# A change to a kernel

A Trainium2 kernel in raw Bass. Each change is traced through the code before it is run; then its result is given, and at the end why.

## The inputs

The reference program's inputs, by name, type and shape:

~~~text
x: float32 [4, 512, 512]
ctx_1024: float32 [4, 512, 256]
L0_xattn_in_proj_w: float32 [512, 256]
L0_xattn_conv_w: float32 [512, 4]
L0_xattn_conv_b: float32 [512]
L0_xattn_x_proj_w: float32 [48, 512]
L0_xattn_dt_proj_w: float32 [512, 16]
L0_xattn_dt_proj_b: float32 [512]
L0_xattn_A_log: float32 [512, 16]
L0_xattn_D: float32 [512]
L0_ffn_norm_w: float32 [512]
L0_ffn_gate_w: float32 [32, 512]
L0_ffn_w13: float32 [32, 512, 512]
L0_ffn_w2: float32 [32, 256, 512]
L0_ffn_shared_gate_w: float32 [512, 256]
L0_ffn_shared_up_w: float32 [512, 256]
L0_ffn_shared_down_w: float32 [256, 512]
L1_xattn_in_proj_w: float32 [512, 256]
L1_xattn_conv_w: float32 [512, 1, 4]
L1_xattn_conv_b: float32 [512]
L1_xattn_x_proj_w: float32 [48, 512]
L1_xattn_dt_proj_w: float32 [512, 16]
L1_xattn_dt_proj_b: float32 [512]
L1_xattn_A_log: float32 [512, 16]
L1_xattn_D: float32 [512]
L1_ffn_Wg: float32 [512, 8]
L1_ffn_bg: float32 [8]
L1_ffn_Wgate: float32 [6, 512, 256]
L1_ffn_bgate: float32 [6, 256]
L1_ffn_Wup: float32 [6, 512, 256]
L1_ffn_bup: float32 [6, 256]
L1_ffn_Wdown: float32 [6, 256, 512]
L1_ffn_bdown: float32 [6, 512]
L1_ffn_Ws_up: float32 [512, 512]
L1_ffn_bs_up: float32 [512]
L1_ffn_Ws_down: float32 [512, 512]
L1_ffn_bs_down: float32 [512]
L2_xattn_Wq: float32 [128, 256]
L2_xattn_bq: float32 [128]
L2_xattn_Wk: float32 [128, 256]
L2_xattn_bk: float32 [128]
L2_ffn_router_w: float32 [64, 512]
L2_ffn_w_gate: float32 [64, 512, 192]
L2_ffn_w_up: float32 [64, 512, 192]
L2_ffn_w_down: float32 [64, 192, 512]
L3_xattn_Wq: float32 [512, 2048]
L3_xattn_Wk: float32 [256, 2048]
L3_xattn_Wv: float32 [256, 2048]
L3_xattn_Wo: float32 [2048, 512]
L3_xattn_gq: float32 [128]
L3_xattn_gk: float32 [128]
L3_ffn_weight1: bfloat16 [1408, 512]
L3_ffn_weight2: bfloat16 [1408, 512]
L3_ffn_weight3: bfloat16 [512, 1408]
~~~

## The kernel

This version passes the check below. Parts that the changes do not touch are left out, as marked.

~~~python
from contextlib import ExitStack
import concourse.bass as bass
from concourse import mybir
F32 = mybir.dt.float32
BF16 = mybir.dt.bfloat16
I32 = mybir.dt.int32
U32 = mybir.dt.uint32
ACT = mybir.ActivationFunctionType
ALU = mybir.AluOpType
AX = mybir.AxisListType
P = 128
B = 4
L = 512
D = 512
T = B * L
NT = T // P
LT = L // P
KD = D // P
DC = 256
KC = DC // P
NS = 16
DR = 16
LN_EPS = 1e-5
EXP_FLOOR = -87.33654
ds = bass.ds
# ... lines 26 to 31 left out
    def sb(self, name, shape, dt=F32):
        return self.ctx.enter_context(self.nc.sbuf_tensor(f"{self.name}_{name}", shape, dt))
    def ps(self, name, shape, dt=F32):
        return self.ctx.enter_context(self.nc.psum_tensor(f"{self.name}_{name}", shape, dt))
    def sem(self, name):
        s = self.ctx.enter_context(self.nc.semaphore(f"{self.name}_{name}"))
        self.sems.append(s)
        return s
# ... lines 40 to 51 left out
class Own:
    def __init__(self, eng, sem):
        self.eng, self.sem, self.base, self.n = eng, sem, 0, 0
    def turn(self, i, per):
        self.start, self.per = self.base + self.n, per
        self.base, self.n = self.start + i * per, 0
    def turns_over(self, count):
        assert self.n == self.per, (self.n, self.per)
        self.base, self.n = self.start + count * self.per, 0
    def step(self, ins):
        ins.then_inc(self.sem, 1)
        self.n += 1
    def settle(self):
        self.eng.wait_ge(self.sem, self.base + self.n + 1)
    def link(self, ins):
        self.step(ins)
        self.settle()
def take_wait(eng, sem):
    eng.sem_inc(sem, 1)
def channels_first(ap):
    return ap.rearrange("(k p) n -> p k n", p=P)
def layer_norm(nc, g, name, zT=None, rms_weight=None, z_dram=None, router=None, keep_stats=None):
    with Stage(nc, name) as st:
# ... lines 75 to 82 left out
        own_dve = st.sem("own_dve")
        own_act = st.sem("own_act")
# ... lines 85 to 96 left out
        with st.block() as block:
            @block.sync
            def _(sp):
                if rms:
                    sp.dma_start(w_sb[:], rms_weight.rearrange("(a n) -> a n", a=1).broadcast_to([P, D])).then_inc(consts_in, 16)
# ... lines 102 to 157 left out
            def _(act):
                act.wait_ge(own_dve, 3)
                act.wait_ge(var_ready, 2)
                act.activation(std[:], mv[:, :, 1], ACT.Sqrt, bias=eps[:, 0:1]).then_inc(std_ready, 1)
                if rms:
                    act.wait_ge(var_ready, 3)
                    act.wait_ge(std_ready, 2)
                    act.activation(std2[:], std2[:], ACT.Sqrt, bias=eps[:, 1:2]).then_inc(std_ready, 1)
                if zT is None:
                    return
                with act.Fori(0, NT // 2) as i:
                    for s in range(2):
                        act.wait_ge(turned[s], i + 2)
                        if router:
                            router.wait_for_reader(act, i, s)
                            act.activation(zTs[:, s, :], psT[:, s, :], ACT.Copy).then_inc(router.zTs_ready, 1)
                        act.activation(zT[:, :, ds((i * 2 + s) * P, P)],
                                       psT[:, s, :].rearrange("p (k n) -> p k n", k=KD), ACT.Copy).then_inc(taken[s], 1)
# ... lines 176 to 178 left out
            def _(pe):
                if zT is None:
                    return
                with pe.Fori(0, NT // 2) as i:
                    for s in range(2):
                        pe.wait_ge(z_ready, i * 2 + s + 2)
                        pe.wait_ge(taken[s], i + 1)
                        for k in range(KD):
                            last = pe.transpose(psT[:, s, k * P:(k + 1) * P], z[:, s, k * P:(k + 1) * P], g.ident[:])
# ... lines 188 to 194 left out
class Router:
# ... lines 196 to 221 left out
        self.before = st.sb("before", [P, E])
# ... lines 223 to 241 left out
    def prepare(self, dve, own):
        dve.wait_ge(self.iotas, 4)
        own.step(dve.tensor_copy(self.iota[:], self.iota_i[:]))
        own.step(dve.tensor_copy(self.tok[:], self.row_i[:]))
        own.step(dve.tensor_copy(self.dump[:], self.dump_i[:]))
# ... lines 247 to 261 left out
    def exponentials(self, act, i, s):
        act.wait_ge(self.clamped, i * 2 + s + 2)
        act.activation(self.e_all[:, s, :], self.logits[:, s, :], ACT.Exp,
                       accum_out=self.z_sum[:, s:s + 1]).then_inc(self.exps_done, 1)
        act.activation(self.e_best[:, s, :], self.best[:, s, :], ACT.Exp).then_inc(self.exps_done, 1)
    def choose(self, dve, own, i, s):
# ... lines 268 to 272 left out
        take_wait(dve, self.tick)
        own.link(dve.max(top, lg))
        own.link(dve.tensor_scalar(lg, lg, top[:, 0:1], EXP_FLOOR, ALU.subtract, ALU.max))
        take_wait(dve, self.tick)
        dve.max(top, lg).then_inc(self.clamped, 1)
        dve.wait_ge(self.clamped, n + 2)
        take_wait(dve, self.tick)
        own.link(dve.max_index(self.which[:, s, :], top, lg))
        own.link(dve.tensor_copy(self.small[:, s, 0, :], self.which[:, s, :]))
        own.link(dve.tensor_tensor(self.onehot[:, s, :, :], self.iota[:].unsqueeze(1).broadcast_to([P, K, E]),
                                   v(0).unsqueeze(2).broadcast_to([P, K, E]), ALU.is_equal))
        dve.tensor_reduce(self.mask[:, s, :], self.onehot[:, s, :, :].rearrange("p k e -> p e k"), AX.X, ALU.add).then_inc(self.mask_ready, 1)
        dve.wait_ge(self.mask_ready, n + 2)
        dve.wait_ge(self.counted, n + 2)
        own.step(dve.tensor_tensor(self.before[:], self.before[:], self.mask[:, s, :], ALU.add))
        own.link(dve.tensor_tensor(self.masked[:, s, :, :], self.onehot[:, s, :, :],
                                   self.psC[:, s, 0:E].unsqueeze(1).broadcast_to([P, K, E]), ALU.mult))
        own.link(dve.tensor_reduce(v(1), self.masked[:, s, :, :], AX.X, ALU.add))
        own.step(dve.tensor_scalar(v(2), v(1), float(C - 1), None, ALU.min))
        own.step(dve.tensor_scalar(v(3), v(1), float(C), None, ALU.is_ge))
        own.link(dve.scalar_tensor_tensor(v(4), v(0), float(C), v(1), ALU.mult, ALU.add))
        own.step(dve.scalar_tensor_tensor(g.slot_of[:, ds(n, 1), 0:K].rearrange("p a k -> p (a k)"), v(0), float(C), v(2), ALU.mult, ALU.add))
        own.link(dve.tensor_tensor(v(5), self.dump[:, s, :], v(4), ALU.subtract))
        own.link(dve.tensor_tensor(v(5), v(5), v(3), ALU.mult))
        dve.wait_ge(self.slots_used, i * 2 + 1)
        own.step(dve.tensor_copy(self.tok_i[:, s:s + 1], self.tok[:]))
        own.link(dve.tensor_tensor(self.slot_i[:, s, :], v(4), v(5), ALU.add))
        dve.tensor_scalar(self.tok[:], self.tok[:], float(P), None, ALU.add).then_inc(self.slots_ready, 1)
        dve.wait_ge(self.exps_done, 2 * n + 2 + 1)
        own.link(dve.reciprocal(self.small[:, s, 6, 0:1], self.z_sum[:, s:s + 1]))
        own.link(dve.tensor_scalar(v(5), self.e_best[:, s, 0:K], self.small[:, s, 6, 0:1], None, ALU.mult))
        own.link(dve.tensor_reduce(self.small[:, s, 6, 1:2], v(5), AX.X, ALU.add))
        own.link(dve.tensor_scalar(self.small[:, s, 6, 1:2], self.small[:, s, 6, 1:2], self.eps, None, ALU.add))
        own.link(dve.reciprocal(self.small[:, s, 6, 2:3], self.small[:, s, 6, 1:2]))
        own.link(dve.tensor_scalar(v(5), v(5), self.small[:, s, 6, 2:3], None, ALU.mult))
        w = g.weight_of[:, ds(n, 1), 0:K].rearrange("p a k -> p (a k)")
        if self.keep_overflow:
            own.step(dve.tensor_copy(w, v(5)))
        else:
            own.link(dve.tensor_scalar(v(3), v(3), -1.0, 1.0, ALU.mult, ALU.add))
            own.step(dve.tensor_tensor(w, v(5), v(3), ALU.mult))
    def scatter(self, pool):
        g, E, K, C = self.g, self.E, self.K, self.C
        pool.iota(self.iota_i[:], [[1, E]], base=0, channel_multiplier=0).then_inc(self.iotas, 1)
        pool.iota(self.row_i[:], [[0, 1]], base=0, channel_multiplier=1).then_inc(self.iotas, 1)
        pool.iota(self.dump_i[:], [[P, 2 * K]], base=E * C, channel_multiplier=1).then_inc(self.iotas, 1)
        table = g.slot_token[0:E * C + 2 * K * P]
        pool.dma_start(table.rearrange("(p n) a -> p (n a)", p=P), g.zeros_i[:, 0:E * C // P + 2 * K]).then_inc(self.table_zeroed, 16)
        pool.wait_ge(self.table_zeroed, 16)
        with pool.Fori(0, NT // 2) as i:
            for s in range(2):
                pool.wait_ge(self.slots_ready, i * 2 + s + 2)
                take_wait(pool, self.pool_tick)
                for k in range(K):
                    pool.indirect_dma_start(table, bass.IndirectOffsetOnAxis(ap=self.slot_i[:, s, k:k + 1], axis=0),
                                            self.tok_i[:, s:s + 1], None).then_inc(self.scattered[s], 16)
                pool.wait_ge(self.scattered[s], 16 * K * (i + 1))
# ... lines 330 to 362 stand in the diff
        convolved = st.sem("convolved")
        u_ready = st.sem("u_ready")
# ... lines 365 to 544 stand in the diff
                    for j in range(4):
                        pool.wait_ge(scanned[j % 2], i * 2 + j // 2 + 2)
                        pool.tensor_tensor(h[:, j, :, :], h[:, j, :, :], bc[:, j, 1, :].unsqueeze(1).broadcast_to([P, ET, L]),
                                           ALU.mult).then_inc(weighted[j], 1)
def experts_wide(nc, g, name, E, C, F, w13, w2):
    CT, FT = C // P, F // P
    with Stage(nc, name) as st:
        idx = st.sb("idx", [P, 2, CT], I32)
        wa = st.sb("wa", [P, 2, KD, 2 * F])
        wb = st.sb("wb", [P, 2, FT, D])
        xg = st.sb("xg", [P, 2, CT, D])
        xgT = st.sb("xgT", [P, 2, KD, C])
        act_g = st.sb("act_g", [P, 2, C])
        hT = st.sb("hT", [P, FT, C])
        out = st.sb("out", [P, 2, CT, D])
        psT = st.ps("psT", [P, 2, C])
        psG = st.ps("psG", [P, 2 * FT, C])
        psO = st.ps("psO", [P, 2, D])
        own_act = st.sem("own_act")
        idx_in = st.sems_of("idx_in", 2)
        w_in = st.sems_of("w_in", 2)
        gathered = [g.pool_sem(f"{name}_gathered{i}") for i in range(2)]
        pool_tick = st.sem("pool_tick")
        turned = st.sem("turned")
        xgT_ready = st.sem("xgT_ready")
        gated = st.sem("gated")
# ... lines 571 to 577 left out
        with st.block() as block:
            @block.sync
            def _(sp):
                def load(e, s):
                    sp.dma_start(idx[:, s, :], table[:, ds(e, 1), :].rearrange("p a j -> p (a j)")).then_inc(idx_in[s], 16)
                    sp.dma_start(wa[:, s, :, :], w13[ds(e, 1), :, :].rearrange("e (k p) n -> p (e k) n", p=P)).then_inc(w_in[s], 16)
                    sp.dma_start(wb[:, s, :, :], w2[ds(e, 1), :, :].rearrange("e (k p) n -> p (e k) n", p=P)).then_inc(w_in[s], 16)
                def store(e, s, done):
                    sp.wait_ge(out_ready, done * CT + 1)
# ... lines 587 to 600 left out
            def _(pool):
                with pool.Fori(0, E // 2) as i:
                    for s in range(2):
                        pool.wait_ge(idx_in[s], i * 16 + 16 + 1)
                        pool.wait_ge(turned, i * 8 + 1)
                        take_wait(pool, pool_tick)
# ... lines 607 to 609 left out
            def turns(eng, first, body):
                first(0, 0)
                with eng.Fori(0, E // 2 - 1) as i:
# ... lines 613 to 617 left out
            def _(pe):
                def turn(e, s):
                    pe.wait_ge(gathered[s], (e + 2 - s) * 8 * CT)
                    for k in range(KD):
                        pe.wait_ge(xgT_ready, e * KD + (k if k else 1))
                        for j in range(CT):
                            last = pe.transpose(psT[:, k % 2, j * P:(j + 1) * P], xg[:, s, j, k * P:(k + 1) * P], g.ident[:])
                        last.then_inc(turned, 1)
                def body(e, s, more):
                    pe.wait_ge(w_in[s], (e + 2 - s) * 16 + 1)
# ... lines 628 to 636 left out
                    if more:
                        turn(e + 1, 1 - s)
# ... lines 639 to 645 left out
                turns(pe, turn, body)
            @block.scalar
            def _(act):
                def take(e, s):
                    for k in range(KD):
                        act.wait_ge(turned, e * KD + k + 2)
                        act.activation(xgT[:, s, k, :], psT[:, k % 2, :], ACT.Copy).then_inc(xgT_ready, 1)
                def body(e, s, more):
                    for f in range(FT):
                        act.wait_ge(gated, e * 2 * FT + 2 * f + 2)
                        act.wait_ge(h_ready, e * FT + 1)
                        act.activation(act_g[:, f, :], psG[:, f, :], ACT.Silu).then_inc(silu_done, 1)
                    if more:
# ... lines 659 to 661 left out
            def _(dve):
                def body(e, s, more):
# ... lines 664 to 673 left out
class Gather:
# ... lines 675 to 682 left out
    def rows_of_tiles(self, pool):
        K, idx = self.K, self.idx
        with pool.Fori(0, NT // 2) as i:
            for s in range(2):
# ... lines 687 to 689 left out
                take_wait(pool, self.pool_tick)
# ... lines 691 to 703 left out
def combine(nc, g, name, slots, K):
    with Stage(nc, name) as st:
        gather = Gather(g, st, K, slots)
        own_dve = st.sem("own_dve")
# ... lines 708 to 720 left out
def experts_narrow(nc, g, name, E, C, F, w_gate, w_up, w_down):
    FH, R = F // 2, 4
    with Stage(nc, name) as st:
# ... lines 724 to 737 left out
        w_in = st.sems_of("w_in", R)
# ... lines 739 to 764 left out
        with st.block() as block:
            @block.sync
            def _(sp):
                def load(i, s):
                    e = i * R + s
                    sp.dma_start(idx[:, s, :], table[:, ds(e, 1), :].rearrange("p e a -> p (e a)")).then_inc(idx_in[s], 16)
                    sp.dma_start(wa[:, s, :, 0:F], w_gate[ds(e, 1), :, :].rearrange("e (k p) n -> p (e k) n", p=P)).then_inc(w_in[s], 16)
                    sp.dma_start(wa[:, s, :, F:2 * F], w_up[ds(e, 1), :, :].rearrange("e (k p) n -> p (e k) n", p=P)).then_inc(w_in[s], 16)
                    sp.dma_start(wb[:, s, :, :], w_down[ds(e, 1), :, :].rearrange("e (k p) n -> p (e k) n", p=FH)).then_inc(w_in[s], 16)
# ... lines 774 to 790 left out
            def _(pool):
                def body(i, s):
# ... lines 793 to 795 left out
                    take_wait(pool, pool_tick)
# ... lines 797 to 800 left out
            def _(pe):
# ... lines 802 to 817 left out
                def body(i, s):
                    e = i * R + s
                    pe.wait_ge(w_in[s], i * 48 + 48 + 1)
# ... lines 821 to 839 left out
            def _(act):
                def take_rows(i, s):
# ... lines 842 to 845 left out
                    act.activation(xgT[:, s % 2, :, :].rearrange("p k n -> p (k n)"), psT[:, s % 2, :], ACT.Copy).then_inc(xgT_ready, 1)
                def body(i, s):
# ... lines 848 to 850 left out
                    act.activation(act_g[:], psG[:, s % 2, 0:F], ACT.Silu).then_inc(silu_done, 1)
# ... lines 852 to 874 left out
def combine_and_shared_expert(nc, g, name, slots, K, zT, F, w_gate, w_up, w_down):
    FT, G = F // P, 512
    GT = G // P
    with Stage(nc, name) as st:
# ... lines 879 to 887 left out
        own_dve = st.sem("own_dve")
        w_in = st.sem("w_in")
# ... lines 890 to 893 left out
        added = st.sem("added")
        with st.block() as block:
            @block.sync
            def _(sp):
                for dst, src in ((wg, w_gate), (wu, w_up), (wd, w_down)):
                    sp.dma_start(dst[:], channels_first(src)).then_inc(w_in, 16)
# ... lines 900 to 903 left out
            def _(pe):
                pe.wait_ge(w_in, 49)
                with pe.Fori(0, T // G) as i:
# ... lines 907 to 914 left out
                    for j in range(GT):
                        pe.wait_ge(added, (i * GT + j - 1 if j else i * GT) + 1)
# ... lines 917 to 921 left out
            def _(act):
                with act.Fori(0, T // G) as i:
                    for f in range(FT):
                        act.wait_ge(gated, i * 2 * FT + 2 * f + 2)
                        act.wait_ge(h_ready, i * FT + 1)
                        act.activation(act_g[:, f, :], psG[:, 0, f, :], ACT.Silu).then_inc(silu_done, 1)
            @block.vector
            def _(dve):
                own = Own(dve, own_dve)
                with dve.Fori(0, T // G) as i:
# ... lines 932 to 943 left out
                    for j in range(GT):
                        dve.wait_ge(down, i * GT + j + 2)
                        x_tile = g.x[:, ds(i * GT + j, 1), :].rearrange("p a n -> p (a n)")
                        dve.tensor_tensor(x_tile, x_tile, psO[:, j % 2, :], ALU.add).then_inc(added, 1)
                own.turns_over(T // G)
class SoftRouter:
    def __init__(self, g, E, n, gateT, bias):
        self.g, self.E, self.n, self.gateT, self.bias = g, E, n, gateT, bias
# ... lines 952 to 955 left out
        self.bias_sb = st.sb("bias", [P, E])
# ... lines 957 to 975 left out
    def load(self, sp):
        sp.dma_start(self.wg[:], self.gateT).then_inc(self.router_in, 16)
        sp.dma_start(self.bias_sb[:], self.bias.rearrange("(a n) -> a n", a=1).broadcast_to([P, self.E])).then_inc(self.router_in, 16)
# ... lines 979 to 994 left out
    def exponentials(self, act, i, s):
        act.wait_ge(self.clamped, i * 2 + s + 2)
        act.activation(self.e_all[:, s, :], self.logits[:, s, :], ACT.Exp).then_inc(self.exps_done, 1)
    def choose(self, dve, own, i, s):
# ... lines 999 to 1002 left out
        take_wait(dve, self.tick)
        own.link(dve.max(top, lg))
        take_wait(dve, self.tick)
# ... lines 1006 to 1010 left out
        dve.tensor_scalar(lg, lg, top[:, 0:1], None, ALU.subtract).then_inc(self.clamped, 1)
# ... lines 1012 to 1019 left out
    def scatter(self, pool):
        pool.iota(self.iota_i[:], [[1, self.E]], base=0, channel_multiplier=0).then_inc(self.iotas, 1)
def soft_experts(nc, g, name, zT, N, F, w_gate, b_gate, w_up, b_up, w_down, b_down, s_up, sb_up, s_down, sb_down, nf4):
    FT, G, ST = F // P, 512, 512 // P
    GT, NG = G // P, T // G
    with Stage(nc, name) as st:
        wa = st.sb("wa", [P, 2, KD, 2 * F])
        wd = st.sb("wd", [P, 2, FT, D])
        cols = st.sb("cols", [P, 2, N, FT])
# ... lines 1029 to 1039 left out
        w_in = st.sems_of("w_in", 2)
# ... lines 1041 to 1045 left out
        own_dve = st.sem("own_dve")
# ... lines 1047 to 1051 left out
        with st.block() as block:
            @block.sync
            def _(sp):
                for dst, src in ((ws[:], channels_first(s_up)), (cols_s[:], sb_up), (cols[:, 0, :, :], b_gate), (cols[:, 1, :, :], b_up),
                                 (wsd[:], channels_first(s_down)), (bs[:], sb_down.rearrange("(a n) -> a n", a=1).broadcast_to([P, D])),
                                 (bd[:].rearrange("p n d -> p (n d)"), b_down.rearrange("(a n) d -> a (n d)", a=1).broadcast_to([P, N * D]))):
                    sp.dma_start(dst, src).then_inc(consts_in, 16)
                def load(e, s):
                    for dst, src, k in ((wa[:, s, :, 0:F], w_gate, P), (wa[:, s, :, F:2 * F], w_up, P), (wd[:, s, :, :], w_down, P)):
                        sp.dma_start(dst, src[ds(e, 1), :, :].rearrange("e (k p) n -> p (e k) n", p=P)).then_inc(w_in[s], 16)
# ... lines 1062 to 1068 left out
            def _(pe):
# ... lines 1070 to 1085 left out
                with pe.Fori(0, N // 2) as e2:
                    for s in range(2):
                        with pe.Fori(0, NG) as i:
                            pe.wait_ge(w_in[s], e2 * 48 + 48 + 1)
# ... lines 1090 to 1107 left out
            def _(act):
                act.wait_ge(consts_in, 113)
                with act.Fori(0, NG) as i:
                    for f in range(ST):
                        act.wait_ge(s_gated, i * ST + f + 2)
                        act.wait_ge(s_down_done, i * GT + 1)
                        act.activation(hT[:, f, :], psG[:, f, :], ACT.Silu, bias=cols_s[:, f:f + 1]).then_inc(s_h, 1)
                with act.Fori(0, N) as e:
                    with act.Fori(0, NG) as i:
                        u = e * NG + i
                        for f in range(FT):
                            act.wait_ge(gated, u * 2 * FT + 2 * f + 2)
                            act.wait_ge(h_ready, u * FT + 1)
                            act.activation(act_g[:, f, :], psG[:, f, :], ACT.Silu,
                                           bias=cols[:, 0, ds(e, 1), f:f + 1].rearrange("p a b -> p (a b)")).then_inc(silu_done, 1)
            @block.vector
            def _(dve):
                own = Own(dve, own_dve)
                dve.wait_ge(consts_in, 113)
                with dve.Fori(0, NT // 2) as i:
                    own.turn(i, 2)
                    for s in range(2):
# ... lines 1130 to 1132 left out
                        dve.tensor_tensor(x_tile, x_tile, tmp[:, s, :], ALU.add).then_inc(s_taken, 1)
# ... lines 1134 to 1162 left out
def feature_attention(nc, g, name, zT, wqT, bq, wkT, bk):
    MT = L // P
    with Stage(nc, name) as st:
        ctxT = st.sb("ctxT", [P, KC, T])
        wq = st.sb("wq", [P, KC, P])
        wk = st.sb("wk", [P, KC, P])
        bias = st.sb("bias", [P, 2])
# ... lines 1170 to 1179 left out
        w_in = st.sem("w_in")
        projected = st.sem("projected")
# ... lines 1182 to 1191 left out
        added = st.sem("added")
# ... lines 1193 to 1261 left out
def cross_attention(nc, g, name, zT, wq, wk, wv, wo, gq, gk):
    H, J = 16, L // P
    SCALE = P ** -0.5
    with Stage(nc, name) as st:
        ctxT = st.sb("ctxT", [P, KC, T])
# ... lines 1267 to 1288 left out
        w_in = st.sem("w_in")
        own_dve = st.sem("own_dve")
        own_act = st.sem("own_act")
        head_in = st.sems_of("head_in", 2)
        projected = st.sem("projected")
        squared = st.sem("squared")
        copied = st.sem("copied")
        summed = st.sem("summed")
# ... lines 1297 to 1308 left out
        y_done = st.sem("y_done")
        added = st.sem("added")
# ... lines 1311 to 1504 left out
class Nf4:
    N, BL, PARTS = 5632, 64, 8
# ... lines 1507 to 1512 left out
    def allocate(self, st):
        N, BL, NB, GP = self.N, self.BL, self.NB, self.GP
        self.w = st.sb("nf4_w", [P, N], BF16)
        self.step = st.sb("nf4_step", [P, N // 2], BF16)
# ... lines 1517 to 1587 left out
    def scale(self, dve, own, n):
# ... lines 1589 to 1613 left out
    def find_codes(self, dve, own, n, half, first):
        cut = slice(half * self.N // 2, (half + 1) * self.N // 2)
        scaled, value, above, step = self.w[:, cut], self.value[:, cut], self.above[:], self.step[:]
# ... lines 1617 to 1634 left out
def turn_weights(nc, g, name, values, groups):
    NW, _, N = values.shape
    R = N // (4 * P)
    with Stage(nc, name) as st:
# ... lines 1639 to 1643 left out
        with st.block() as block:
# ... lines 1645 to 1659 left out
            def copy_out(eng, parity, copy):
                for i in range(parity, NW * R, 2):
                    eng.wait_ge(turned, i + 2)
                    dst = groups[i // R](v[:, i // R, :], i % R)[1]
# ... lines 1664 to 1670 left out
def nf4_feed_forward(nc, g, name, zT, w1T, w2T, w3T, F):
    FT, G = F // P, 512
    GT = G // P
    with Stage(nc, name) as st:
# ... lines 1675 to 1682 left out
        added = st.sem("added")
# ... lines 1684 to 1724 left out
        def sb(name, shape, dt=F32):
            return ctx.enter_context(nc.sbuf_tensor(name, shape, dt))
# ... lines 1727 to 1730 left out
        g.ident, g.ones, g.earlier = (sb(n, [P, P]) for n in ("ident", "ones", "earlier"))
# ... lines 1732 to 1738 left out
        g.ctxT = a["ctxT"]
# ... lines 1740 to 1821 left out
def laid_out(inputs):
# ... lines 1823 to 1827 left out
    for n in ("L0_xattn", "L1_xattn"):
        cols = [a[f"{n}_conv_w"].reshape(D, 4), a[f"{n}_conv_b"][:, None], a[f"{n}_dt_proj_b"][:, None],
# ... lines 1830 to 1872 left out
~~~

## The check

Each version is built for the chip and then run in the instruction-level simulator with its race detector on. The run must end, and the outputs must be finite and agree with the reference within bounds. A version can fail by a data race, a semaphore race, a deadlock, NaN or inf, wrong values, a read of memory that it has not written, or a refusal by the build. The simulator fills memory that was never written with NaN and refuses most reads of bytes that still belong to an earlier tile.

## Change 1, to the kernel above

~~~diff
--- before.py
+++ after.py
@@ -330,33 +330,34 @@
                 pool.sem_inc(self.slots_used, 1)
 def mixer(nc, g, name, w):
     ET = D // P
+    HT = ET // 2
     with Stage(nc, name) as st:
-        ctxT = st.sb("ctxT", [P, KC, T])
+        ctxT = st.sb("ctxT", [P, KC, L])
         w_in = st.sb("w_in", [P, KC, D])
         w_x = st.sb("w_x", [P, ET, DR + 2 * NS])
         w_dt = st.sb("w_dt", [DR, D])
         cols = st.sb("cols", [P, ET, 7 + NS])
         A = st.sb("A", [P, ET, NS])
-        diagD = st.sb("diagD", [P, ET, P])
+        diag = st.sb("diag", [P, 5, ET, P])
         xpad = st.sb("xpad", [P, ET, L + 3])
         u = st.sb("u", [P, ET, L])
         delta = st.sb("delta", [P, ET, L])
+        delta_next = st.sb("delta_next", [P, ET, L])
         du = st.sb("du", [P, ET, L])
         gate = st.sb("gate", [P, ET, L])
         x_dbl = st.sb("x_dbl", [DR + 2 * NS, L])
+        relu = st.sb("relu", [P, HT, L])
+        soft = st.sb("soft", [P, HT, L])
+        tail = st.sb("tail", [P, HT, L])
         decay = st.sb("decay", [P, 2, ET, L])
         h = st.sb("h", [P, 4, ET, L])
         bc = st.sb("bc", [P, 4, 2, L])
-        conv, soft = h[:, 0, :, :], h[:, 1, :, :]
-        tail, relu = h[:, 2, :, :], h[:, 3, :, :]
-        yT = h[:, 0, :, :]
         psY = st.ps("psY", [P, ET, L])
         psA = st.ps("psA", [P, 4, L])
         bc_rows = nc.dram_tensor(f"{name}_bc_rows", (B, NS, 2, L), F32).ap()
         weights_in = st.sem("weights_in")
+        ctx_in = st.sem("ctx_in")
         own_dve = st.sem("own_dve")
-        own_act = st.sem("own_act")
-        own_pool = st.sem("own_pool")
         a_exp = st.sem("a_exp")
         projected = st.sem("projected")
         padded = st.sem("padded")
@@ -365,180 +366,247 @@
         dbl_done = st.sem("dbl_done")
         dbl_copied = st.sem("dbl_copied")
         step_done = st.sem("step_done")
-        logs_ready = st.sem("logs_ready")
-        relu_ready = st.sem("relu_ready")
-        abs_done = st.sem("abs_done")
+        act_soft = st.sem("act_soft")
+        dve_soft = st.sem("dve_soft")
         exp_done = st.sem("exp_done")
         plus_one = st.sem("plus_one")
+        logs_ready = st.sem("logs_ready")
         delta_ready = st.sem("delta_ready")
+        delta_copied = st.sem("delta_copied")
+        du_ready = st.sem("du_ready")
         rows_stored = st.sem("rows_stored")
         bc_in = st.sems_of("bc_in", 4)
+        driven = st.sem("driven")
         decayed = st.sem("decayed")
         scanned = st.sems_of("scanned", 2)
         weighted = st.sems_of("weighted", 4)
         summed = st.sems_of("summed", 4)
-        y_done = st.sem("y_done")
         gate_ready = st.sem("gate_ready")
         y_gated = st.sem("y_gated")
         y_turned = st.sem("y_turned")
         added = st.sem("added")
         flat = lambda ap: ap.rearrange("p e n -> p (e n)")
+        def sequences(eng, main):
+            main(0, True, True)
+            with eng.Fori(1, B - 1) as b:
+                main(b, False, True)
+            main(B - 1, False, False)
         with st.block() as block:
             @block.sync
             def _(sp):
-                for dst, src in ((ctxT[:], g.ctxT), (w_in[:], w["in_projT"]), (w_x[:], w["x_projT"]),
-                                 (w_dt[:], w["dt_projT"]), (cols[:], w["cols"])):
+                for dst, src in ((w_in[:], w["in_projT"]), (w_x[:], w["x_projT"]), (w_dt[:], w["dt_projT"]), (cols[:], w["cols"])):
                     sp.dma_start(dst, src).then_inc(weights_in, 16)
-                with sp.Fori(0, B) as b:
+                def load_context(b):
+                    sp.dma_start(ctxT[:], g.ctxT[:, :, ds(b * L, L)]).then_inc(ctx_in, 16)
+                def store_rows(b):
                     sp.wait_ge(dbl_copied, b + 2)
                     for half in range(2):
                         sp.dma_start(bc_rows[ds(b, 1), :, half, :].rearrange("b n l -> (b n) l"),
                                      x_dbl[DR + half * NS:DR + (half + 1) * NS, :]).then_inc(rows_stored, 16)
-                    with sp.Fori(0, NS // 4) as i:
-                        for j in range(4):
-                            sp.wait_ge(rows_stored, 32 * b + 32 + 1)
-                            sp.wait_ge(weighted[j], b * 4 + i + 1)
-                            sp.dma_start(bc[:, j, :, :].rearrange("p a l -> p (a l)"),
-                                         bc_rows[ds(b, 1), ds(i * 4 + j, 1), :, :].rearrange("b n a l -> (b n) (a l)")
-                                         .broadcast_to([P, 2 * L])).then_inc(bc_in[j], 16)
+                def main(b, first, more):
+                    if more:
+                        sp.wait_ge(projected, b * ET + ET + 1)
+                        load_context(b + 1)
+                    for n in range(NS):
+                        sp.wait_ge(rows_stored, 32 * b + 32 + 1)
+                        sp.wait_ge(weighted[n % 4], b * 4 + n // 4 + 1)
+                        sp.dma_start(bc[:, n % 4, :, :].rearrange("p a l -> p (a l)"),
+                                     bc_rows[ds(b, 1), n:n + 1, :, :].rearrange("b n a l -> (b n) (a l)")
+                                     .broadcast_to([P, 2 * L])).then_inc(bc_in[n % 4], 16)
+                        if n == 15 and more:
+                            store_rows(b + 1)
+                load_context(0)
+                store_rows(0)
+                sequences(sp, main)
             @block.tensor
             def _(pe):
-                pe.wait_ge(weights_in, 81)
-                pe.wait_ge(own_dve, 1 + ET + 1)
-                with pe.Fori(0, B) as b:
-                    pe.wait_ge(added, b * LT + 1)
-                    for et in range(ET):
+                def project(b, ets):
+                    for et in ets:
                         for k in range(KC):
-                            last = pe.matmul(psA[:, et, :], w_in[:, k, et * P:(et + 1) * P],
-                                             ctxT[:, k, ds(b * L, L)], start=(k == 0), stop=(k == KC - 1))
+                            last = pe.matmul(psA[:, et, :], w_in[:, k, et * P:(et + 1) * P], ctxT[:, k, :],
+                                             start=(k == 0), stop=(k == KC - 1))
                         last.then_inc(projected, 1)
+                def convolve(b, et):
+                    pe.wait_ge(padded, b * ET + et + 2)
+                    for tap in range(4):
+                        last = pe.matmul(psA[:, et, :], diag[:, tap, et, :], xpad[:, et, tap:tap + L], start=(tap == 0), stop=(tap == 3))
+                    last.then_inc(convolved, 1)
+                def project_steps(b):
                     for et in range(ET):
                         pe.wait_ge(u_ready, b * ET + et + 2)
-                        last = pe.matmul(psA[0:DR + 2 * NS, 0, :], w_x[:, et, :], u[:, et, :],
-                                         start=(et == 0), stop=(et == ET - 1))
+                        last = pe.matmul(psA[0:DR + 2 * NS, 0, :], w_x[:, et, :], u[:, et, :], start=(et == 0), stop=(et == ET - 1))
                     last.then_inc(dbl_done, 1)
-                    for et in range(ET):
-                        pe.matmul(psY[:, et, :], diagD[:, et, :], u[:, et, :], start=True, stop=False,
-                                  skip_group_check=True)
+                def widen_steps(b):
                     pe.wait_ge(dbl_copied, b + 2)
                     for et in range(ET):
-                        last = pe.matmul(psA[:, et, :], w_dt[:, et * P:(et + 1) * P], x_dbl[0:DR, :], start=True, stop=True)
-                        last.then_inc(step_done, 1)
-                    with pe.Fori(0, NS // 4 - 1) as i:
-                        for j in range(4):
-                            pe.wait_ge(weighted[j], b * 4 + i + 2)
-                            for et in range(ET):
-                                last = pe.matmul(psY[:, et, :], g.ident[:], h[:, j, et, :], start=False, stop=False,
-                                                 skip_group_check=True)
-                            last.then_inc(summed[j], 1)
-                    for j in range(4):
-                        pe.wait_ge(weighted[j], b * 4 + 4 + 1)
-                        for et in range(ET):
-                            last = pe.matmul(psY[:, et, :], g.ident[:], h[:, j, et, :], start=False, stop=(j == 3),
-                                             skip_group_check=True)
-                        last.then_inc(summed[j], 1)
+                        pe.matmul(psA[:, et, :], w_dt[:, et * P:(et + 1) * P], x_dbl[0:DR, :], start=True, stop=True).then_inc(step_done, 1)
+                def turn_output(b):
                     pe.wait_ge(y_gated, b + 2)
                     for lt in range(LT):
                         for et in range(ET):
-                            last = pe.transpose(psA[:, lt, et * P:(et + 1) * P], yT[:, et, lt * P:(lt + 1) * P], g.ident[:])
+                            last = pe.transpose(psA[:, lt, et * P:(et + 1) * P], gate[:, et, lt * P:(lt + 1) * P], g.ident[:])
                         last.then_inc(y_turned, 1)
+                def main(b, first, more):
+                    if not first:
+                        turn_output(b - 1)
+                    for et in range(ET):
+                        pe.matmul(psY[:, et, :], diag[:, 4, et, :], u[:, et, :], start=True, stop=False, skip_group_check=True)
+                    for n in range(NS):
+                        pe.wait_ge(weighted[n % 4], b * 4 + n // 4 + 2)
+                        for et in range(ET):
+                            last = pe.matmul(psY[:, et, :], g.ident[:], h[:, n % 4, et, :], start=False, stop=(n == NS - 1),
+                                             skip_group_check=True)
+                        last.then_inc(summed[n % 4], 1)
+                        if more:
+                            if n == 1:
+                                pe.wait_ge(ctx_in, 16 * b + 32 + 1)
+                                pe.wait_ge(added, b * LT + 1)
+                                project(b + 1, (0, 1))
+                            elif n == 2:
+                                project(b + 1, (2, 3))
+                            elif 3 <= n < 7:
+                                convolve(b + 1, n - 3)
+                            elif n == 8:
+                                project_steps(b + 1)
+                            elif n == 10:
+                                widen_steps(b + 1)
+                pe.wait_ge(weights_in, 65)
+                pe.wait_ge(ctx_in, 17)
+                project(0, range(ET))
+                pe.wait_ge(own_dve, 5 * ET + 2)
+                for et in range(ET):
+                    convolve(0, et)
+                project_steps(0)
+                widen_steps(0)
+                sequences(pe, main)
+                turn_output(B - 1)
             @block.scalar
             def _(act):
-                act.wait_ge(weights_in, 81)
-                act.activation(A[:], cols[:, :, 7:7 + NS], ACT.Exp).then_inc(a_exp, 1)
-                act.wait_ge(own_dve, 2 + ET + 1)
-                own = Own(act, own_act)
-                with act.Fori(0, B) as b:
-                    own.turn(b, 1)
-                    for et in range(ET):
+                def pad(b, ets):
+                    for et in ets:
                         act.wait_ge(projected, b * ET + et + 2)
                         act.activation(xpad[:, et, 3:3 + L], psA[:, et, :], ACT.Copy).then_inc(padded, 1)
+                def silus(b):
+                    act.wait_ge(du_ready, b + 1)
                     for et in range(ET):
                         act.wait_ge(convolved, b * ET + et + 2)
-                        act.activation(u[:, et, :], conv[:, et, :], ACT.Silu, bias=cols[:, et, 4:5]).then_inc(u_ready, 1)
+                        act.activation(u[:, et, :], psA[:, et, :], ACT.Silu, bias=cols[:, et, 4:5]).then_inc(u_ready, 1)
+                def gates(b):
+                    act.wait_ge(y_turned, b * LT + 1)
                     for et in range(ET):
                         last = act.activation(gate[:, et, :], g.x[:, ds(b * ET + et, 1), :].rearrange("p a n -> p (a n)"), ACT.Silu,
                                               bias=g.shift[:, ds(b * ET + et, 1)], scale=g.rstd[:, ds(b * ET + et, 1)])
                     last.then_inc(gate_ready, 1)
+                def copy_steps(b):
                     act.wait_ge(dbl_done, b + 2)
+                    act.wait_ge(rows_stored, 32 * b + 1)
                     act.activation(x_dbl[:], psA[0:DR + 2 * NS, 0, :], ACT.Copy).then_inc(dbl_copied, 1)
-                    for et in range(ET):
+                def softplus(b, r):
+                    ets = range(r * HT, (r + 1) * HT)
+                    log = flat(delta_next[:, r * HT:(r + 1) * HT, :])
+                    act.wait_ge(delta_ready, b * 2 + r + 1)
+                    for et in ets:
                         act.wait_ge(step_done, b * ET + et + 2)
-                        last = act.activation(relu[:, et, :], psA[:, et, :], ACT.Identity, bias=cols[:, et, 5:6])
-                    own.link(last)
-                    act.activation(flat(delta[:]), flat(relu), ACT.Abs).then_inc(abs_done, 1)
-                    act.wait_ge(abs_done, b + 2)
-                    act.activation(flat(soft), flat(delta[:]), ACT.Exp, scale=-1.0).then_inc(exp_done, 1)
-                    act.wait_ge(plus_one, b + 2)
-                    act.activation(flat(delta[:]), flat(tail), ACT.Ln).then_inc(logs_ready, 1)
-                    act.wait_ge(delta_ready, b + 2)
-                    with act.Fori(0, NS // 2) as i:
-                        for s in range(2):
-                            act.wait_ge(scanned[s], b * (NS // 2) + i + 1)
-                            for et in range(ET):
-                                last = act.activation(decay[:, s, et, :], delta[:, et, :], ACT.Exp,
-                                                      scale=A[:, et, ds(i * 2 + s, 1)])
-                            last.then_inc(decayed, 1)
-                own.turns_over(B)
+                        act.activation(relu[:, et - r * HT, :], psA[:, et, :], ACT.Relu, bias=cols[:, et, 5:6])
+                        last = act.activation(delta_next[:, et, :], psA[:, et, :], ACT.Abs, bias=cols[:, et, 5:6])
+                    last.then_inc(act_soft, 1)
+                    act.wait_ge(act_soft, b * 2 + r + 2)
+                    act.activation(flat(soft[:]), log, ACT.Exp, scale=-1.0).then_inc(exp_done, 1)
+                    act.wait_ge(plus_one, b * 2 + r + 2)
+                    act.activation(log, flat(tail[:]), ACT.Ln).then_inc(logs_ready, 1)
+                def main(b, first, more):
+                    act.wait_ge(delta_ready, b * 2 + 3)
+                    act.activation(flat(delta[:]), flat(delta_next[:]), ACT.Copy).then_inc(delta_copied, 1)
+                    act.wait_ge(delta_copied, b + 2)
+                    for n in range(NS):
+                        act.wait_ge(scanned[n % 2], b * (NS // 2) + n // 2 + 1)
+                        for et in range(ET):
+                            last = act.activation(decay[:, n % 2, et, :], delta[:, et, :], ACT.Exp, scale=A[:, et, n:n + 1])
+                        last.then_inc(decayed, 1)
+                        if more and n == 5:
+                            pad(b + 1, (0, 1))
+                        if more and n == 6:
+                            pad(b + 1, (2, 3))
+                        if n == 10:
+                            if more:
+                                silus(b + 1)
+                            gates(b)
+                            act.preload_act_table_set("natural_log_exp_and_others")
+                        if more and n == 12:
+                            copy_steps(b + 1)
+                        if more and n == 14:
+                            softplus(b + 1, 0)
+                        if more and n == 15:
+                            softplus(b + 1, 1)
+                act.wait_ge(weights_in, 65)
+                act.activation(A[:], cols[:, :, 7:7 + NS], ACT.Exp).then_inc(a_exp, 1)
+                act.wait_ge(own_dve, 5 * ET + 3)
+                pad(0, range(ET))
+                silus(0)
+                copy_steps(0)
+                act.preload_act_table_set("natural_log_exp_and_others")
+                softplus(0, 0)
+                softplus(0, 1)
+                sequences(act, main)
             @block.vector
             def _(dve):
-                own = Own(dve, own_dve)
-                own.step(dve.memset(xpad[:, :, 0:3], 0.0))
-                dve.wait_ge(weights_in, 81)
-                for et in range(ET):
-                    own.step(dve.tensor_scalar(diagD[:, et, :], g.ident[:], cols[:, et, 6:7], None, ALU.mult))
-                dve.wait_ge(a_exp, 2)
-                own.link(dve.tensor_scalar(A[:], A[:], -1.0, None, ALU.mult))
-                with dve.Fori(0, B) as b:
-                    own.turn(b, 3 * ET + 4 + NS)
-                    for et in range(ET):
-                        dve.wait_ge(padded, b * ET + et + 2)
-                        own.link(dve.tensor_scalar(conv[:, et, :], xpad[:, et, 0:L], cols[:, et, 0:1], None, ALU.mult))
-                        for tap in range(1, 4):
-                            out = dve.scalar_tensor_tensor(conv[:, et, :], xpad[:, et, tap:tap + L], cols[:, et, tap:tap + 1],
-                                                           conv[:, et, :], ALU.mult, ALU.add)
-                            if tap < 3:
-                                own.link(out)
-                            else:
-                                out.then_inc(convolved, 1)
-                    dve.wait_ge(abs_done, b + 2)
-                    dve.tensor_scalar(flat(relu), flat(relu), 0.0, None, ALU.max).then_inc(relu_ready, 1)
-                    dve.wait_ge(exp_done, b + 2)
-                    dve.tensor_scalar(flat(tail), flat(soft), 1.0, None, ALU.add).then_inc(plus_one, 1)
-                    dve.wait_ge(logs_ready, b + 2)
-                    own.link(dve.scalar_tensor_tensor(flat(delta[:]), flat(tail), 1.0, flat(delta[:]), ALU.is_gt, ALU.mult))
-                    own.link(dve.scalar_tensor_tensor(flat(tail), flat(tail), -1.0, flat(soft), ALU.add, ALU.subtract))
-                    dve.wait_ge(relu_ready, b + 2)
-                    own.link(dve.tensor_tensor(flat(tail), flat(relu), flat(tail), ALU.subtract))
-                    dve.tensor_tensor(flat(delta[:]), flat(delta[:]), flat(tail), ALU.add).then_inc(delta_ready, 1)
-                    dve.wait_ge(delta_ready, b + 2)
-                    own.step(dve.tensor_tensor(flat(du[:]), flat(delta[:]), flat(u[:]), ALU.mult))
-                    inner = own.n
-                    with dve.Fori(0, NS // 4) as i:
-                        for j in range(4):
-                            n = i * 4 + j
-                            if j == 0:
-                                dve.wait_ge(own_dve, own.base + inner + 1)
-                            dve.wait_ge(bc_in[j], (b * 4 + i) * 16 + 16 + 1)
-                            dve.wait_ge(summed[j], b * 4 + i + 1)
-                            dve.tensor_tensor(h[:, j, :, :], du[:], bc[:, j, 0, :].unsqueeze(1).broadcast_to([P, ET, L]),
-                                              ALU.mult).then_inc(own_dve, 1)
-                            dve.wait_ge(own_dve, own.base + inner + n + 2)
-                            dve.wait_ge(decayed, b * NS + n + 2)
-                            for et in range(ET):
-                                last = dve.tensor_tensor_scan(h[:, j, et, :], decay[:, j % 2, et, :], h[:, j, et, :], 0.0,
-                                                              ALU.mult, ALU.add)
-                            last.then_inc(scanned[j % 2], 1)
-                    own.n += NS
+                def softplus(b, r):
+                    log = flat(delta_next[:, r * HT:(r + 1) * HT, :])
+                    done = b * 6 + r * 3
+                    dve.wait_ge(exp_done, b * 2 + r + 2)
+                    dve.tensor_scalar(flat(tail[:]), flat(soft[:]), 1.0, None, ALU.add).then_inc(plus_one, 1)
+                    dve.wait_ge(logs_ready, b * 2 + r + 2)
+                    dve.scalar_tensor_tensor(log, flat(tail[:]), 1.0, log, ALU.is_gt, ALU.mult).then_inc(dve_soft, 1)
+                    dve.wait_ge(dve_soft, done + 2)
+                    dve.scalar_tensor_tensor(flat(tail[:]), flat(tail[:]), -1.0, flat(soft[:]), ALU.add, ALU.subtract).then_inc(dve_soft, 1)
+                    dve.wait_ge(dve_soft, done + 3)
+                    dve.tensor_tensor(flat(tail[:]), flat(relu[:]), flat(tail[:]), ALU.subtract).then_inc(dve_soft, 1)
+                    dve.wait_ge(dve_soft, done + 4)
+                    dve.tensor_tensor(log, log, flat(tail[:]), ALU.add).then_inc(delta_ready, 1)
+                def gate_output(b):
                     for j in range(4):
                         dve.wait_ge(summed[j], b * 4 + 4 + 1)
                     dve.wait_ge(gate_ready, b + 2)
-                    dve.tensor_tensor(flat(yT), flat(psY[:]), flat(gate[:]), ALU.mult).then_inc(y_gated, 1)
+                    dve.tensor_tensor(flat(gate[:]), flat(psY[:]), flat(gate[:]), ALU.mult).then_inc(y_gated, 1)
+                def add_output(b):
                     for lt in range(LT):
                         dve.wait_ge(y_turned, b * LT + lt + 2)
                         x_tile = g.x[:, ds(b * LT + lt, 1), :].rearrange("p a n -> p (a n)")
                         dve.tensor_tensor(x_tile, x_tile, psA[:, lt, :], ALU.add).then_inc(added, 1)
-                own.turns_over(B)
+                def main(b, first, more):
+                    dve.wait_ge(delta_ready, b * 2 + 3)
+                    dve.tensor_tensor(flat(du[:]), flat(delta_next[:]), flat(u[:]), ALU.mult).then_inc(du_ready, 1)
+                    dve.wait_ge(du_ready, b + 2)
+                    for n in range(NS):
+                        j = n % 4
+                        dve.wait_ge(bc_in[j], (b * 4 + n // 4) * 16 + 16 + 1)
+                        dve.wait_ge(summed[j], b * 4 + n // 4 + 1)
+                        dve.tensor_tensor(h[:, j, :, :], du[:], bc[:, j, 0, :].unsqueeze(1).broadcast_to([P, ET, L]),
+                                          ALU.mult).then_inc(driven, 1)
+                        dve.wait_ge(driven, b * NS + n + 2)
+                        dve.wait_ge(decayed, b * NS + n + 2)
+                        for et in range(ET):
+                            last = dve.tensor_tensor_scan(h[:, j, et, :], decay[:, n % 2, et, :], h[:, j, et, :], 0.0, ALU.mult, ALU.add)
+                        last.then_inc(scanned[n % 2], 1)
+                        if not first and n == 1:
+                            gate_output(b - 1)
+                        if not first and n == 2:
+                            add_output(b - 1)
+                    if more:
+                        softplus(b + 1, 0)
+                        softplus(b + 1, 1)
+                dve.memset(xpad[:, :, 0:3], 0.0).then_inc(own_dve, 1)
+                dve.wait_ge(weights_in, 65)
+                for tap, col in enumerate((0, 1, 2, 3, 6)):
+                    for et in range(ET):
+                        dve.tensor_scalar(diag[:, tap, et, :], g.ident[:], cols[:, et, col:col + 1], None, ALU.mult).then_inc(own_dve, 1)
+                dve.wait_ge(a_exp, 2)
+                dve.tensor_scalar(A[:], A[:], -1.0, None, ALU.mult).then_inc(own_dve, 1)
+                softplus(0, 0)
+                softplus(0, 1)
+                sequences(dve, main)
+                gate_output(B - 1)
+                add_output(B - 1)
             @block.gpsimd
             def _(pool):
                 with pool.Fori(0, B * NS // 4) as i:
~~~

### Trace

1. The diff, hunk by hunk.
- Allocation: `ctxT` shrinks to one sequence. `diagD` becomes `diag` with 5 taps. `delta_next` is added, and `relu`, `soft` and `tail` become half-size buffers of their own instead of parts of `h`. `conv` and `yT` go.
- Semaphores: `ctx_in`, `act_soft`, `dve_soft`, `delta_copied`, `du_ready` and `driven` arrive. `own_act`, `own_pool`, `relu_ready`, `abs_done` and `y_done` go.
- sync: context is loaded per sequence, and rows are stored one sequence ahead.
- tensor: the convolution moves to PE in `psA`, and sequence b+1 is interleaved into the loop over n.
- scalar: padding, silus, gates, step copies and softplus are interleaved.
- vector: `softplus`, `gate_output` and `add_output` move, and `du` is made from `delta_next`.
- gpsimd is unchanged: it multiplies `h` by `bc` and increments `weighted[j]`.

2. Wait convention. Waits carry one more than the count of increments (`pe.wait_ge(weights_in, 65)` is 4×16+1), so semaphores begin at 1. With four weight DMAs, 65 is right. `ctx_in` reaches 17 after load 0 and 16b+33 after load b+1, matching `16 * b + 32 + 1`.
`own_dve` gets one memset, 5·ET=20 diag steps and one A step. PE waits 5·ET+2 = 22, which is memset plus diags (1+21). ACT waits 23, which adds A.

3. Space per partition in bytes.
- `ctxT` 4096, `w_in` 4096, `w_x` 768, `w_dt` 2048, `cols` 368, `A` 256, `diag` 10240.
- `xpad` 8240; `u`, `delta`, `delta_next`, `du`, `gate` 8192 each, 40960 together; `x_dbl` 2048.
- `relu`, `soft`, `tail` 4096 each, 12288 together; `decay` 16384, `h` 32768, `bc` 16384.
The sum is 150944. The old version had 16384 for `ctxT`, 2048 for `diagD`, no `delta_next` and no separate trio, about 134.5 KB. Growth is 16384 bytes: −12288 + 8192 + 8192 + 12288. Global tensors include `g.x`, 16 tiles of 2 KiB, so 32768, plus `ident`, `ones` and `earlier` at 1536. The 1730s and the global lists are left out, so the total cannot be formed. About 185 KB is visible, against roughly 208 KiB usable (212992). Other stages, such as `experts_wide`, hold larger buffers of their own: `wa` alone is 2·4·2F·4 bytes. PSUM is unchanged: `psY` 4 banks and `psA` 4 banks.

4. PSUM `psA` hand-offs, bank et for et 0..3. In the prologue PE runs `project(0, range(ET))`, then `convolve(0, et)` after `padded` ≥ et+2. ACT reads bank et for the pad and increments `padded`, so the convolution write to bank et follows the read. `project_steps(0)` writes bank 0 only after `u_ready` ≥ 2, that is after silu 0 has read bank 0. `widen_steps` waits `dbl_copied` ≥ 2 before bank 0. Banks 1..3 had their silus read before `project_steps` ended, because it waits `u_ready` up to ET+1.
Softplus on ACT reads the banks at `step_done` ≥ et+2. In `main(0)`, n=1, PE waits `added` ≥ 1 and then runs `project(1,(0,1))`, which overwrites banks 0 and 1. What shows that softplus(0,0) has read them? `weighted[1]` ≥ 2 is met at n=1; that needs the scan, hence `decayed`, which ACT issues after both softplus calls, with `delta_ready` ≥ 3 between. All four banks are therefore read. For b+1, softplus(b+1,·) sits after n=14 and 15 on ACT, and PE next touches `psA` in `turn_output(b)` at the start of main(b+1). What orders that against softplus(b+1,1)? It waits `y_gated` ≥ b+2. `gate_output(b)` runs on DVE in main(b+1) after the n=1 scan, past `delta_ready` ≥ (b+1)·2+3, which follows softplus(b+1,1). Closed.

5. `turn_output(b-1)` to `project(b+1)`. PE enters main(b) with `turn_output(b-1)`, waiting `y_gated` ≥ b+1. DVE's `gate_output(b-1)` runs after its n=1 scan of sequence b, needing `summed[j]` ≥ b·4+1, which PE did in main(b-1). The scans n=0 and 1 of b need `decayed`, `bc_in` and `summed`, none of which waits on PE's main(b). PE then transposes and increments `y_turned`. DVE proceeds to n=2 (`summed[2]` ≥ 4b+1, already met) and runs `add_output(b-1)` when `y_turned` arrives. At n=3 the same count holds. At n=4, `summed[0]` ≥ 4b+2 needs PE's n=0, past the turn. PE at n=1 waits `added` ≥ 4b+1, which is all of `add_output(b-1)`; DVE does this after scan 2 and needs only `y_turned`. No cycle.

6. `psY` before DVE has read it. PE's `psY` matmuls of diag tap 4 with start=True in main(b) come after `turn_output(b-1)`, which waited `y_gated` ≥ b+1, set by the DVE read of `psY`. For b=0 nothing precedes. `u` is read there: PE itself waited on `u_ready` in `project_steps(b)`. Each `psY[:, et]` is one bank, so `start` clears only its own.

7. `u` reuse. `silus(b+1)` at ACT n=10 waits `du_ready` ≥ b+2, meaning `du` for b has read `u`. PE's `psY` read of `u` in main(b) is ordered by `convolved` ≥ (b+1)·4+et+2, issued later on PE; matmuls complete in program order, per the Trainium skill's TensorE page. Closed.

8. `gate` reuse. `gates(b)` at n=10 of main(b) waits `y_turned` ≥ 4b+1, that is all turns of b−1. It reads `g.x` row tiles b·ET+et while DVE's `add_output(b-1)` writes tiles (b−1)·4+lt: disjoint. `add_output(b)` writes tiles b·4+lt after `y_turned`, past `gate_ready`. DVE writes `gate` in place, element on element.

9. `xpad` reuse. `pad(b+1)` at ACT n=5 waits `projected`; PE's `project(b+1)` follows `convolve(b)` in order. PE's convolve at n=3 waits `padded`, from ACT n=5. ACT at n=5 has first passed `scanned[1]` ≥ 8b+3 (scan 3), which needs no PE step beyond n=2. Pad (0,1) needs `project` at PE n=1, pad (2,3) at PE n=2. Then ACT n=6 needs scan 4, which needs `summed[0]` for n=0: done. ACT n=7 needs scan 5, so `summed[1]`, incremented before project at n=1. PE at n=3 increments `summed[3]`, then convolves 0. Good.

10. Silus at ACT n=10. They need convolve 3 at PE n=6, so `weighted[2]` for n=6, from scan 6. ACT at n=10 has written decay for 10, past scan 8. PE reaches n=6. `gates` needs earlier turns only. PE n=8 `project_steps` needs all four silus; `weighted[0]` for n=8 is there. DVE scan 12 needs PE n=8's `summed`, incremented before. ACT n=12 `copy_steps` needs `dbl_done` (PE n=8) and, with b+1 passed, `rows_stored` ≥ 32(b+1)+1, meaning the rows of b are stored. PE n=10 `widen_steps` waits `dbl_copied` ≥ b+3. ACT n=12 is past scan 10, and PE n=10 increments `summed[2]` first. DVE scan 13 needs `summed[1]` of n=9: fine. Scan 14 needs n=10: fine. Scan 15 needs n=11, after widen, which needs ACT n=12; ACT n=12 waits scan 10 only. No cycle.

11. Softplus at ACT n=14 and 15. ACT n=14 writes decay 14, then `softplus(b+1,0)`: `delta_ready` ≥ 2b+3, met. After `exp_done` it waits `plus_one` from DVE, whose softplus runs after scan 15. Scan 15 needs `decayed` ≥ 16b+17, which is ACT's n=15 exponential. ACT issues that only after `softplus(b+1,0)` is finished.
So ACT sits at `act.wait_ge(plus_one, b * 2 + r + 2)` inside n=14, with its argument b+1, for `plus_one` = 4 when b=0. `plus_one` is 3 after the two prologue calls. DVE raises it to 4 only in `if more: softplus(b + 1, 0)`, after the whole `for n in range(NS)`. In that loop at n=15 it waits `decayed` ≥ 0·16+15+2 = 17. ACT has incremented `decayed` for n=0..14, so it stands at 16. Is there another source of either increment? `plus_one` is raised only in DVE's `softplus`, and `decayed` only in ACT's main. The indentation puts `if more:` at the level of `for n`, outside it. Each engine's queue is in order, so neither can advance.

12. The order at ACT n=14 once more: `act.wait_ge(scanned[0], ...)`, four Exps with `then_inc(decayed, 1)`, then `if more and n == 14: softplus(b + 1, 0)`. The Ln and its `plus_one` wait lie inside the same function, so the block is not split across turns. The step 11 finding stands for b=0, with more=True.

13. Remaining places, briefly. sync issues `store_rows(b+1)` at n=15, waiting `dbl_copied` ≥ b+3, supplied at ACT n=12. PE waits at n=15 for `weighted[3]`, which needs scan 15, so PE and gpsimd stop behind it. In the prologue the same pair works, since DVE runs `softplus(0, 0)` straight away. `delta_next` reuse is guarded by ACT order and `delta_copied`, while `du` reads it before DVE's own later softplus; ACT's overwriting Abs at n=14 follows scans that follow `du`.

14. Weighing. Operands, banks and buffer reuse close as traced. The cycle between ACT's `plus_one` wait and DVE's `decayed` wait is certain on every schedule in the first sequence. An unformed space total is only a possibility. The forecast is a hang in `main(0, True, True)`, with DVE at n=15 and ACT after n=14.

Verdict before the run: it deadlocks (chance of passing: 4 in 100).

### Result

The version deadlocked.

~~~text
DeadlockException: Deadlock detected!
simulate(): machine quiescent with 39 timeline(s) still parked — deadlock:
  core 0 I-1156: parked on SemWait { wait: SyncWait { sync_type: semaphore, id: 128, ant_name: Some("m0_plus_one"), wait_mode: sem_ge_imm, wait_value: Some(4), wait_reg: None }, receive_overhead_ns: 8 }
  core 0 I-13016: parked on SemWait { wait: SyncWait { sync_type: semaphore, id: 145, ant_name: Some("m0_weighted3"), wait_mode: sem_ge_reg, wait_value: None, wait_reg: Some("SP_tmp_340") }, receive_overhead_ns: 0 }
  core 0 I-1695: parked on SemWait { wait: SyncWait { sync_type: semaphore, id: 139, ant_name: Some("m0_decayed"), wait_mode: sem_ge_imm, wait_value: Some(17), wait_reg: None }, receive_overhead_ns: 7 }
[cut]
~~~

## Trying a fix

Step 11 found this cycle: `m0_plus_one` at 4 is ACT's wait, `m0_decayed` at 17 DVE's. The `m0_weighted3` wait is a follower on SP; the rest is cut. DVE must run `softplus(b + 1, 0)` between turns 14 and 15, matching ACT's interleaving.

~~~diff
--- before.py
+++ after.py
@@ -593,6 +593,7 @@
                         if not first and n == 2:
                             add_output(b - 1)
+                        if more and n == 14:
+                            softplus(b + 1, 0)
                     if more:
-                        softplus(b + 1, 0)
                         softplus(b + 1, 1)
                 dve.memset(xpad[:, :, 0:3], 0.0).then_inc(own_dve, 1)
~~~

DVE's scan 14 needs only the 15 decays ACT has issued, so DVE then answers `exp_done` and raises `plus_one` to 4. ACT finishes its Ln and issues decay 15, and half 1 meets DVE after the loop. Counts, `delta_next` and `tail` keep their order through `delta_ready` and `logs_ready`, with no new buffer. The remaining risk is a race or wrong value in later sequences that the hang hid; the traced hand-offs make that the smaller chance. Chance of passing: 86 in 100.

The patched version passed the check.

The run confirms the order: the check passes, though the patched version was not run on a chip. The patch cures the cycle and keeps the interleaving; it gives up having scan 15 ahead of half 0's softplus. "needs only the 15 decays" is false: scan 14 also waits on `bc_in[2]`, `summed[2]` and `driven`. "DVE must run" is too wide: moving both of ACT's calls past ACT's loop would also break the cycle.

## Why change 1 failed

The rule is that of in-order queues: a wait can be met only if its increment does not stand behind a wait that needs a later instruction of the waiting queue. It comes from the code, where neither increment has another source, and from the Trainium skill's PSUM page, by which ACT and DVE are strict FIFO. A chip would hang too. Before the change both engines finished the softplus ahead of their loops over the states, so no decay that DVE needed first stood behind ACT's wait for `plus_one`.

The trace in hindsight. The forecast was right. Step 11 decided it, and step 12 fixed the place after the four Exps of n=14; both hold.

Step 3 rested on left-out lines: the total could not be formed, and `F` of `experts_wide` is not printed, so its "larger buffers" was a guess. The first run settles the space doubt, since the program was built and simulated. Of the buffer reuse in steps 4 to 10 it reached only what precedes the hang; the patched version ran to the end, so the check covered the reuse in all four sequences.

To carry over. When work for the next sequence is interleaved into one engine's loop, check that every wait it makes there is met by its partner before the partner needs a later turn of that same loop; here ACT's n=14 waited on DVE work placed after n=15.
